# Two transformer layers with cross attention and mixture-of-experts over four batches

A Trainium2 kernel in Tile, and a series of changes to it. Each change is traced through the code, then its result is given.

The kernel runs four phases over four batches: `layer0_attention`, `layer0_experts`, `layer1_attention` and `layer1_experts`, keeping the activations `x` in pool `res` throughout. Matmuls and transposes write the pools `ps_s`, `ps_t` and `ps_m`, two slots each, and the vector and scalar engines move the results into SBUF tiles of `res`, `k8`, `k4`, `big` and `sm`. In both attention phases the turning of probabilities trails the scores by `SKEW` = 2 row blocks, and `mha_prep` of the next batch is issued before the last head of the current one. In the expert phases the weights of the next expert are loaded into `k8` while the current one runs. Tile derives waits from the reads and writes of each tile, and gives a slot to a new tile only after all accessors of the earlier one.

## The inputs

The reference program's inputs, by name, type and shape:

~~~text
x: float32 [4, 512, 256]
ctx_1024: float32 [4, 1024, 256]
mask_BxSxS2_bf1: bool [4, 512, 1024]
L0_xattn_w_sim: float32 [768]
L0_xattn_b_sim: float32 [1]
L0_xattn_W_qv: float32 [1024, 256]
L0_xattn_b_qv: float32 [256]
L0_ffn_gate_w: float32 [12, 256]
L0_ffn_expert_bias: float32 [12]
L0_ffn_w1: float32 [8, 512, 256]
L0_ffn_w2: float32 [8, 256, 512]
L1_xattn_Wq: float32 [256, 256]
L1_xattn_Wkv: float32 [256, 512]
L1_xattn_Wo: float32 [256, 256]
L1_ffn_Wg: float32 [256, 8]
L1_ffn_alpha: float32 [8]
L1_ffn_ln_w: float32 [8, 256]
L1_ffn_ln_b: float32 [8, 256]
L1_ffn_fc1_w: float32 [8, 256, 1024]
L1_ffn_fc1_b: float32 [8, 1024]
L1_ffn_fc2_w: float32 [8, 1024, 256]
L1_ffn_fc2_b: float32 [8, 256]
~~~

## The kernel

This version passes the check below.

~~~python
from contextlib import ExitStack
import concourse.bass as bass
import concourse.tile as tile
from concourse import mybir
from concourse.masks import make_identity
from concourse._compat import with_exitstack
F32 = mybir.dt.float32
BF16 = mybir.dt.bfloat16
I32 = mybir.dt.int32
U8 = mybir.dt.uint8
AF = mybir.ActivationFunctionType
ALU = mybir.AluOpType
AX = mybir.AxisListType
PSUM = bass.MemoryType.PSUM
P = 128
NB = 4
S = 512
NT = S // P
M = 1024
NJ = M // P
D = 256
NC = D // P
NH = 4
HD = 64
E0 = 8
ET0 = 12
FF0 = 512
E1 = 8
FF1 = 1024
EPS = 1e-5
ATT_SCALE = 0.125
MASKED = 3.0e38
LEAST = -1.0e38
TAKEN = -3.0e38
@with_exitstack
def two_layers(ctx: ExitStack, tc: tile.TileContext, io, out):
    nc = tc.nc
    const = ctx.enter_context(tc.tile_pool(name="const", bufs=1))
    res = ctx.enter_context(tc.tile_pool(name="res", bufs=1))
    k8 = ctx.enter_context(tc.tile_pool(name="k8", bufs=5))
    big = ctx.enter_context(tc.tile_pool(name="big", bufs=2))
    k4 = ctx.enter_context(tc.tile_pool(name="k4", bufs=11))
    sm = ctx.enter_context(tc.tile_pool(name="sm", bufs=4))
    ps_s = ctx.enter_context(tc.tile_pool(name="ps_s", bufs=2, space=PSUM))
    ps_t = ctx.enter_context(tc.tile_pool(name="ps_t", bufs=2, space=PSUM))
    ps_m = ctx.enter_context(tc.tile_pool(name="ps_m", bufs=2, space=PSUM))
    def t8(shape, name, dt=F32):
        return k8.tile(shape, dt, tag="k8", name=name)
    def t4(shape, name, dt=F32):
        return k4.tile(shape, dt, tag="k4", name=name)
    def tbig(name):
        return big.tile([P, NJ, S], F32, tag="big", name=name)
    def tsmall(shape, tag, dt=F32):
        return sm.tile(shape, dt, tag=tag, name=tag, bufs=2 if tag.startswith("rt_") else None)
    def score_ps(name):
        return ps_s.tile([P, 2, 512], F32, tag="s", name=name)
    def tr_ps(name):
        return ps_t.tile([P, 512], F32, tag="t", name=name)
    def mm_ps(name):
        return ps_m.tile([P, 512], F32, tag="m", name=name)
    ident = const.tile([P, P], F32, tag="ident", name="ident")
    make_identity(nc, ident)
    ones = const.tile([P, P], F32, tag="ones", name="ones")
    nc.gpsimd.memset(ones, 1.0)
    eps = const.tile([P, 1], F32, tag="eps", name="eps")
    nc.gpsimd.memset(eps, EPS)
    desc_i = const.tile([P, ET0], I32, tag="desc_i", name="desc_i")
    nc.gpsimd.iota(desc_i, [[-1, ET0]], base=ET0, channel_multiplier=0)
    desc = const.tile([P, ET0], F32, tag="desc", name="desc")
    nc.gpsimd.tensor_copy(desc, desc_i)
    def small(name, shape, src):
        t = const.tile(shape, F32, tag=name, name=name)
        nc.scalar.dma_start(out=t, in_=src)
        return t
    x = []
    ctxT = []
    ctxn = {}
    def load_ctxn(b):
        t = t8([P, NJ, D], f"ctxn_{b}")
        nc.sync.dma_start(out=t, in_=io["ctx"][b].rearrange("(j p) d -> p j d", p=P))
        ctxn[b] = t
    for b in range(NB):
        t = res.tile([P, NT, D], F32, tag=f"x{b}", name=f"x_{b}")
        nc.sync.dma_start(out=t, in_=io["x"][b].rearrange("(t p) d -> p t d", p=P))
        x.append(t)
        if b == 0:
            wsim = small("wsim", [P, 3, NC], io["w_sim"])
            bsim = small("bsim", [P, 1], io["b_sim"].partition_broadcast(P))
        t = res.tile([P, NC, M], F32, tag=f"ctxT{b}", name=f"ctxT_{b}")
        nc.sync.dma_start(out=t, in_=io["ctxT"][b].rearrange("(c p) m -> p c m", p=P))
        ctxT.append(t)
        if b == 0:
            load_ctxn(0)
            wqv = t8([P, 8, D], "wqv")
            nc.sync.dma_start(out=wqv, in_=io["W_qv"].rearrange("(k p) d -> p k d", p=P))
    bqv = small("bqv", [1, D], io["b_qv"])
    gate_w = small("gate_w", [P, NC, ET0], io["gate_wT"].rearrange("(c p) e -> p c e", p=P))
    gate_b = small("gate_b", [1, ET0], io["expert_bias"])
    wg = small("wg", [P, NC, E1], io["Wg"].rearrange("(c p) e -> p c e", p=P))
    alpha = small("alpha", [P, E1], io["alpha"].partition_broadcast(P))
    lnw = small("lnw", [P, NC, E1], io["ln_w"])
    lnb = small("lnb", [P, NC, E1], io["ln_b"])
    fc1b = small("fc1b", [P, E1, FF1 // P], io["fc1_b"])
    fc2b = small("fc2b", [E1, D], io["fc2_b"])
    wq = small("wq", [P, NC, D], io["Wq"].rearrange("(c p) n -> p c n", p=P))
    wkv = small("wkv", [P, NC, 2 * D], io["Wkv"].rearrange("(c p) n -> p c n", p=P))
    wo = small("wo", [P, NC, D], io["Wo"].rearrange("(c p) n -> p c n", p=P))
    def layernorm(src, name):
        st = tsmall([P, NT, 6], "ln_st")
        mv = tsmall([P, NT, 2], "ln_mv")
        for t in range(NT):
            nc.vector.bn_stats(out=st[:, t, :], in_=src[:, t, :])
            nc.vector.bn_aggr(out=mv[:, t, :], in_=st[:, t, :])
        sd = tsmall([P, NT], "ln_sd")
        nc.scalar.activation(sd, mv[:, :, 1], AF.Sqrt, bias=eps)
        rs = tsmall([P, NT], "ln_rs")
        nc.vector.reciprocal(rs, sd)
        dst = t4([P, NT, D], name)
        for t in range(NT):
            nc.vector.tensor_scalar(
                dst[:, t, :], src[:, t, :], mv[:, t, 0:1], rs[:, t : t + 1], ALU.subtract, ALU.mult
            )
        return dst
    def transposed(src, name):
        for c in range(NC):
            pt = tr_ps(f"{name}_{c}")
            for t in range(NT):
                nc.tensor.transpose(pt[:, bass.ts(t, P)], src[:, t, bass.ts(c, P)], ident)
            yield c, pt
    def to_sbuf(dst, src, name):
        for c, pt in transposed(src, name):
            if c % 2 == 0:
                nc.vector.tensor_copy(dst[:, c, :], pt)
            else:
                nc.scalar.copy(dst[:, c, :], pt)
        return dst
    def router(srcT, w, bias, ne, name):
        lg_ps = mm_ps(f"lg_{name}")
        lg = lg_ps[:, 0 : NT * ne].rearrange("p (t e) -> p t e", e=ne)
        for t in range(NT):
            for c in range(NC):
                nc.tensor.matmul(
                    lg[:, t, :], srcT[:, c, bass.ts(t, P)], w[:, c, :],
                    start=(c == 0), stop=(bias is None and c == NC - 1),
                )
            if bias is not None:
                nc.tensor.matmul(lg[:, t, :], ones[0:1, :], bias, start=False, stop=True)
        shape = [P, NT, ne]
        by_e = desc[:, ET0 - ne :].unsqueeze(1).to_broadcast(shape)
        def over(v):
            return v.unsqueeze(2).to_broadcast(shape)
        l1 = tsmall(shape, f"rt_l{ne}")
        nc.vector.tensor_copy(l1, lg)
        def first_greatest(l, k):
            m = tsmall([P, NT], f"rt_m{k}")
            nc.vector.tensor_reduce(m, l, AX.X, ALU.max)
            o = tsmall(shape, f"rt_o{k}_{ne}")
            nc.vector.tensor_tensor(o, l, over(m), ALU.is_equal)
            nc.vector.tensor_tensor(o, o, by_e, ALU.mult)
            at = tsmall([P, NT], f"rt_at{k}")
            nc.vector.tensor_reduce(at, o, AX.X, ALU.max)
            nc.vector.tensor_tensor(o, o, over(at), ALU.is_equal)
            return m, o
        m1, o1 = first_greatest(l1, 1)
        l2 = tsmall(shape, f"rt_l2{ne}")
        nc.vector.scalar_tensor_tensor(l2, o1, TAKEN, l1, ALU.mult, ALU.add)
        m2, o2 = first_greatest(l2, 2)
        d = tsmall([P, NT], "rt_d")
        nc.vector.tensor_tensor(d, m2, m1, ALU.subtract)
        e = tsmall([P, NT], "rt_e")
        nc.scalar.activation(e, d, AF.Exp)
        den = tsmall([P, NT], "rt_den")
        nc.vector.tensor_scalar(den, e, 1.0, None, ALU.add)
        p1 = tsmall([P, NT], "rt_p1")
        nc.vector.reciprocal(p1, den)
        p2 = tsmall([P, NT], "rt_p2")
        nc.vector.tensor_tensor(p2, e, p1, ALU.mult)
        comb = sm.tile(shape, F32, tag=f"comb_{ne}", name=f"comb_{name}")
        nc.vector.tensor_tensor(comb, o1, over(p1), ALU.mult)
        nc.vector.tensor_tensor(o2, o2, over(p2), ALU.mult)
        nc.vector.tensor_tensor(comb, comb, o2, ALU.add)
        return comb
    def softmax_exp(dst, src, scale, negmax):
        tot = tsmall([P, 1], "sx_tot")
        nc.scalar.activation(dst, src, AF.Exp, bias=negmax, scale=scale, accum_out=tot)
        rt = tsmall([P, 1], "sx_rt")
        nc.vector.reciprocal(rt, tot)
        nc.vector.tensor_scalar(dst, dst, rt, None, ALU.mult)
    def turn_probs(dst, p, t, name):
        for g in range(2):
            pt = tr_ps(f"{name}_{g}")
            for j in range(4):
                nc.tensor.transpose(pt[:, bass.ts(j, P)], p[:, bass.ts(4 * g + j, P)], ident)
            d = dst[:, 4 * g : 4 * g + 4, bass.ts(t, P)]
            s = pt.rearrange("p (j n) -> p j n", n=P)
            if g == 0:
                nc.vector.tensor_copy(d, s)
            else:
                nc.scalar.copy(d, s)
    def sim_prep(b):
        xn = layernorm(x[b], f"xn0_{b}")
        eT = t4([P, NC, S], f"eT_{b}")
        qT = t4([P, NC, S], f"q0T_{b}")
        for c, pt in transposed(xn, f"eTp_{b}"):
            nc.vector.tensor_copy(eT[:, c, :], pt)
            nc.vector.tensor_scalar(
                qT[:, c, :], eT[:, c, :], wsim[:, 2, c : c + 1], wsim[:, 1, c : c + 1], ALU.mult, ALU.add
            )
        negmax = tsmall([P, NT], "s0_negmax")
        return dict(b=b, xn=xn, eT=eT, qT=qT, negmax=negmax)
    def sim_scores(st, t):
        b = st["b"]
        sp = score_ps(f"s0_{b}_{t}")
        for c in range(NC):
            for h in range(2):
                nc.tensor.matmul(
                    sp[:, h, :], st["qT"][:, c, bass.ts(t, P)], ctxT[b][:, c, bass.ts(h, 512)],
                    start=(c == 0), stop=(c == NC - 1),
                )
        spf = sp.rearrange("p h n -> p (h n)")
        nm = st["negmax"][:, t : t + 1]
        nc.vector.tensor_reduce(nm, spf, AX.X, ALU.max, negate=True)
        p = t4([P, M], f"p0_{b}_{t}")
        softmax_exp(p, spf, 1.0, nm)
        return p
    def sim_finish(st, aT):
        b, xn, eT = st["b"], st["xn"], st["eT"]
        rp = mm_ps(f"r0_{b}")
        for t in range(NT):
            for c in range(NC):
                nc.tensor.matmul(
                    rp[:, t : t + 1], eT[:, c, bass.ts(t, P)], wsim[:, 0, c : c + 1],
                    start=(c == 0), stop=(c == NC - 1),
                )
        mx = tsmall([P, NT], "b0_mx")
        nc.vector.scalar_tensor_tensor(mx, rp[:, 0:NT], bsim, st["negmax"], ALU.add, ALU.subtract)
        m1 = tsmall([P, 1], "b0_m1")
        nc.vector.tensor_reduce(m1, mx, AX.X, ALU.max)
        gp = tr_ps(f"g0_{b}")
        nc.tensor.transpose(gp[0:1, 0:P], m1, ident)
        g = tsmall([1, 1], "b0_g")
        nc.vector.tensor_reduce(g, gp[0:1, 0:P], AX.X, ALU.max, negate=True)
        hq = t4([P, NC, S], f"hqT_{b}")
        eh = t4([P, NC, S], f"ehT_{b}")
        def attend(c):
            op = mm_ps(f"hq_{b}_{c}")
            for j in range(NJ):
                nc.tensor.matmul(
                    op, ctxn[b][:, j, bass.ts(c, P)], aT[:, j, :], start=(j == 0), stop=(j == NJ - 1)
                )
            nc.scalar.copy(hq[:, c, :], op)
            nc.vector.tensor_tensor(eh[:, c, :], op, eT[:, c, :], ALU.mult)
        attend(0)
        bp = tr_ps(f"gb0_{b}")
        nc.tensor.matmul(bp[:, 0:1], ones[0:1, :], g, start=True, stop=True)
        gb = tsmall([P, 1], "b0_gb")
        nc.vector.tensor_copy(gb, bp[:, 0:1])
        eb = tsmall([P, NT], "b0_eb")
        es = tsmall([P, 1], "b0_es")
        nc.scalar.activation(eb, mx, AF.Exp, bias=gb, accum_out=es)
        attend(1)
        hp = tr_ps(f"hc0_{b}")
        nc.tensor.matmul(hp[:, NC : NC + 1], ones, es, start=True, stop=True)
        for c in range(NC):
            for t in range(NT):
                nc.tensor.matmul(
                    hp[:, c : c + 1], xn[:, t, bass.ts(c, P)], eb[:, t : t + 1],
                    start=(t == 0), stop=(t == NT - 1),
                )
        rt = tsmall([P, 1], "b0_rt")
        nc.vector.reciprocal(rt, hp[:, NC : NC + 1])
        hc = tsmall([P, NC], "b0_hc")
        nc.vector.tensor_scalar(hc, hp[:, 0:NC], rt, None, ALU.mult)
        weff = sm.tile([P, NC, D], F32, tag="weff", name=f"weff_{b}", bufs=1)
        for c in range(NC):
            nc.vector.scalar_tensor_tensor(
                weff[:, c, :], wqv[:, 6 + c, :], hc[:, c : c + 1], wqv[:, c, :], ALU.mult, ALU.add
            )
        for t in range(NT):
            op = mm_ps(f"hcq_{b}_{t}")[:, 0:D]
            nc.tensor.matmul(op, ones[0:1, :], bqv, start=True, stop=False)
            for c in range(NC):
                nc.tensor.matmul(op, hq[:, c, bass.ts(t, P)], wqv[:, 2 + c, :], start=False, stop=False)
                nc.tensor.matmul(op, eh[:, c, bass.ts(t, P)], wqv[:, 4 + c, :], start=False, stop=False)
            for c in range(NC):
                nc.tensor.matmul(
                    op, eT[:, c, bass.ts(t, P)], weff[:, c, :], start=False, stop=(c == NC - 1)
                )
            nc.vector.tensor_tensor(x[b][:, t, :], op, x[b][:, t, :], ALU.add)
    SKEW = 2
    def layer0_attention():
        st = sim_prep(0)
        pend = []
        def drain():
            s, t, p = pend.pop(0)
            if t == 0:
                s["aT"] = tbig(f"a0T_{s['b']}")
            turn_probs(s["aT"], p, t, f"a0t_{s['b']}_{t}")
            if t == NT - 1:
                sim_finish(s, s["aT"])
        for b in range(NB):
            for t in range(NT):
                pend.append((st, t, sim_scores(st, t)))
                if t == NT - 1 and b + 1 < NB:
                    load_ctxn(b + 1)
                    st = sim_prep(b + 1)
                if len(pend) > SKEW:
                    drain()
        while pend:
            drain()
    def mha_prep(b):
        mask = t4([P, NT, M], f"mask_{b}", U8)
        nc.gpsimd.dma_start(out=mask, in_=io["mask"][b].rearrange("(t p) m -> p t m", p=P))
        kT = t8([P, NC, M], f"kT_{b}")
        for n in range(NC):
            for h in range(2):
                op = mm_ps(f"k_{b}_{n}_{h}")
                for c in range(NC):
                    nc.tensor.matmul(
                        op, wkv[:, c, bass.ts(n, P)], ctxT[b][:, c, bass.ts(h, 512)],
                        start=(c == 0), stop=(c == NC - 1),
                    )
                if h == 0:
                    nc.scalar.copy(kT[:, n, bass.ts(h, 512)], op)
                else:
                    nc.vector.tensor_copy(kT[:, n, bass.ts(h, 512)], op)
        v = t8([P, NJ, D], f"v_{b}")
        for g in range(NJ // 2):
            op = mm_ps(f"v_{b}_{g}")
            for k in range(2):
                for c in range(NC):
                    nc.tensor.matmul(
                        op[:, bass.ts(k, D)], ctxT[b][:, c, bass.ts(2 * g + k, P)], wkv[:, c, D : 2 * D],
                        start=(c == 0), stop=(c == NC - 1),
                    )
            d = v[:, 2 * g : 2 * g + 2, :].rearrange("p j n -> p (j n)")
            if g % 2 == 0:
                nc.vector.tensor_copy(d, op)
            else:
                nc.scalar.copy(d, op)
        xn = layernorm(x[b], f"xn2_{b}")
        xT = to_sbuf(t4([P, NC, S], f"xn2T_{b}"), xn, f"xn2Tp_{b}")
        qT = t4([P, NC, S], f"q2T_{b}")
        for n in range(NC):
            op = mm_ps(f"q_{b}_{n}")
            for c in range(NC):
                nc.tensor.matmul(
                    op, wq[:, c, bass.ts(n, P)], xT[:, c, :], start=(c == 0), stop=(c == NC - 1)
                )
            if n == 0:
                nc.vector.tensor_copy(qT[:, n, :], op)
            else:
                nc.scalar.copy(qT[:, n, :], op)
        return dict(b=b, kT=kT, v=v, qT=qT, mask=mask)
    def mha_scores(st, h, t):
        b, n, r = st["b"], h // 2, (h % 2) * HD
        if h == 0:
            if t == 0:
                st["mbias"] = t8([P, NT, M], f"mbias_{b}", BF16)
            nc.vector.tensor_scalar(
                st["mbias"][:, t, :], st["mask"][:, t, :], 1.0, MASKED, ALU.subtract, ALU.mult
            )
        sp = score_ps(f"s2_{b}_{h}_{t}")
        for k in range(2):
            nc.tensor.matmul(
                sp[:, k, :], st["qT"][r : r + HD, n, bass.ts(t, P)], st["kT"][r : r + HD, n, bass.ts(k, 512)],
                start=True, stop=True,
            )
        p = t4([P, M], f"p2_{b}_{h}_{t}")
        mx = tsmall([P, 1], "s2_mx")
        nc.vector.tensor_tensor_reduce(
            p, sp.rearrange("p h n -> p (h n)"), st["mbias"][:, t, :], 1.0, LEAST, ALU.add, ALU.max, mx
        )
        nm = tsmall([P, 1], "s2_nm")
        nc.vector.tensor_scalar(nm, mx, -ATT_SCALE, None, ALU.mult)
        softmax_exp(p, p, ATT_SCALE, nm)
        return p
    def mha_values(st, h, aT):
        b, n, r = st["b"], h // 2, (h % 2) * HD
        if h % 2 == 0:
            st["op"] = mm_ps(f"o_{b}_{n}")
        op = st["op"]
        for j in range(NJ):
            nc.tensor.matmul(
                op[r : r + HD, :], st["v"][:, j, bass.ts(h, HD)], aT[:, j, :],
                start=(j == 0), stop=(j == NJ - 1),
            )
        if h == 0:
            st["oT"] = t4([P, NC, S], f"oT_{b}")
        if h % 2 == 1:
            nc.vector.tensor_copy(st["oT"][:, n, :], op)
    def mha_out(st):
        b, oT = st["b"], st["oT"]
        for t in range(NT):
            op = mm_ps(f"wo_{b}_{t}")[:, 0:D]
            for c in range(NC):
                nc.tensor.matmul(
                    op, oT[:, c, bass.ts(t, P)], wo[:, c, :], start=(c == 0), stop=(c == NC - 1)
                )
            nc.vector.tensor_tensor(x[b][:, t, :], op, x[b][:, t, :], ALU.add)
    def layer1_attention():
        st = mha_prep(0)
        pend = []
        def drain():
            s, h, t, p = pend.pop(0)
            if t == 0:
                s["aT"] = tbig(f"a2T_{s['b']}_{h}")
            turn_probs(s["aT"], p, t, f"a2t_{s['b']}_{h}_{t}")
            if t == NT - 1:
                mha_values(s, h, s["aT"])
                if h == NH - 1:
                    mha_out(s)
        for b in range(NB):
            cur = st
            for h in range(NH):
                for t in range(NT):
                    pend.append((cur, h, t, mha_scores(cur, h, t)))
                    if len(pend) > SKEW:
                        drain()
                if h == NH - 2 and b + 1 < NB:
                    st = mha_prep(b + 1)
        while pend:
            drain()
    def experts(ne, load, up, down):
        pend = []
        w = load(0)
        for e in range(ne):
            cur = w
            for b in range(NB):
                pend.append((e, b, cur, up(e, b, cur)))
                if b == 0 and e + 1 < ne:
                    w = load(e + 1)
                if len(pend) > 1:
                    down(*pend.pop(0))
        down(*pend.pop(0))
    def add_experts_output(e, b, w2, nf, hT, comb, last):
        for t in range(NT):
            if t % 2 == 0:
                op = mm_ps(f"y_{e}_{b}_{t}")
            y = op[:, bass.ts(t % 2, D)]
            for f in range(nf):
                nc.tensor.matmul(
                    y, hT[:, f, bass.ts(t, P)], w2[:, f, :], start=(f == 0), stop=(f == nf - 1)
                )
            xs = x[b][:, t, :]
            nc.vector.scalar_tensor_tensor(xs, y, comb[:, t, e : e + 1], xs, ALU.mult, ALU.add)
        if last:
            nc.sync.dma_start(out=out[b].rearrange("(t p) d -> p t d", p=P), in_=x[b])
    def ffn0_load(e):
        w = t8([P, 2, 1024], f"w0_{e}")
        nc.sync.dma_start(
            out=w[:, 0, :].rearrange("p (c f) -> p c f", c=NC),
            in_=io["w1T"][e].rearrange("(c p) f -> p c f", p=P),
        )
        nc.sync.dma_start(
            out=w[:, 1, :].rearrange("p (f d) -> p f d", d=D),
            in_=io["w2T"][e].rearrange("(f p) d -> p f d", p=P),
        )
        return (
            w[:, 0, :].rearrange("p (c f) -> p c f", c=NC),
            w[:, 1, :].rearrange("p (f d) -> p f d", d=D),
        )
    def layer0_experts():
        nf = FF0 // P
        xT, combs = [], []
        for b in range(NB):
            xn = layernorm(x[b], f"xn1_{b}")
            t = res.tile([P, NC, S], F32, tag=f"xT{b}", name=f"xn1T_{b}")
            xT.append(to_sbuf(t, xn, f"xn1Tp_{b}"))
            comb = router(t, gate_w, gate_b, ET0, f"l0_{b}")
            combs.append(comb)
            wz = tsmall([P, NT], "wz")
            nc.vector.tensor_reduce(wz, comb[:, :, E0:], AX.X, ALU.add)
            for k in range(NT):
                xs = x[b][:, k, :]
                nc.vector.scalar_tensor_tensor(xs, xn[:, k, :], wz[:, k : k + 1], xs, ALU.mult, ALU.add)
        def up(e, b, w):
            hT = tbig(f"h0_{e}_{b}")
            for g in range(nf // 2):
                hp = score_ps(f"hp0_{e}_{b}_{g}")
                for k in range(2):
                    for c in range(NC):
                        nc.tensor.matmul(
                            hp[:, k, :], w[0][:, c, bass.ts(2 * g + k, P)], xT[b][:, c, :],
                            start=(c == 0), stop=(c == NC - 1),
                        )
                nc.scalar.activation(hT[:, 2 * g : 2 * g + 2, :], hp, AF.Silu)
            return hT
        def down(e, b, w, hT):
            add_experts_output(e, b, w[1], nf, hT, combs[b], False)
        experts(E0, ffn0_load, up, down)
    def ffn1_load(e):
        w1 = t8([P, NC, FF1], f"fc1_{e}")
        nc.sync.dma_start(out=w1, in_=io["fc1_w"][e].rearrange("(c p) f -> p c f", p=P))
        w2 = t8([P, FF1 // P, D], f"fc2_{e}")
        nc.sync.dma_start(out=w2, in_=io["fc2_w"][e].rearrange("(f p) d -> p f d", p=P))
        return w1, w2
    def layer1_experts():
        nf = FF1 // P
        zT, combs = [], []
        for b in range(NB):
            xn = layernorm(x[b], f"xn3_{b}")
            xnT = to_sbuf(t4([P, NC, S], f"xn3T_{b}"), xn, f"xn3Tp_{b}")
            z = layernorm(xn, f"z_{b}")
            t = res.tile([P, NC, S], F32, tag=f"xT{b}", name=f"zT_{b}")
            zT.append(to_sbuf(t, z, f"zTp_{b}"))
            comb = router(xnT, wg, None, E1, f"l1_{b}")
            nc.vector.tensor_tensor(
                comb, comb, alpha.unsqueeze(1).to_broadcast([P, NT, E1]), ALU.mult
            )
            combs.append(comb)
            cp = tr_ps(f"cT_{b}")
            for k in range(NT):
                nc.tensor.transpose(cp[0:E1, bass.ts(k, P)], comb[:, k, :], ident)
            cT = sm.tile([E1, S], F32, tag="combT", name=f"combT_{b}", bufs=1)
            nc.scalar.copy(cT, cp[0:E1, :])
            for k in range(NT):
                op = mm_ps(f"b2_{b}_{k}")[:, 0:D]
                nc.tensor.matmul(op, cT[:, bass.ts(k, P)], fc2b, start=True, stop=True)
                xs = x[b][:, k, :]
                nc.vector.tensor_tensor(xs, op, xs, ALU.add)
        def up(e, b, w):
            h = t4([P, NC, S], f"hdn_{e}_{b}")
            for c in range(NC):
                nc.vector.tensor_scalar(
                    h[:, c, :], zT[b][:, c, :], lnw[:, c, e : e + 1], lnb[:, c, e : e + 1], ALU.mult, ALU.add
                )
            aT = tbig(f"a1_{e}_{b}")
            for g in range(nf // 2):
                hp = score_ps(f"hp1_{e}_{b}_{g}")
                for k in range(2):
                    f = 2 * g + k
                    for c in range(NC):
                        nc.tensor.matmul(
                            hp[:, k, :], w[0][:, c, bass.ts(f, P)], h[:, c, :],
                            start=(c == 0), stop=(c == NC - 1),
                        )
                    nc.scalar.activation(
                        aT[:, f, :], hp[:, k, :], AF.Gelu_apprx_tanh, bias=fc1b[:, e, f : f + 1]
                    )
            return aT
        def down(e, b, w, aT):
            add_experts_output(e, b, w[1], nf, aT, combs[b], e == E1 - 1)
        experts(E1, ffn1_load, up, down)
    layer0_attention()
    layer0_experts()
    layer1_attention()
    layer1_experts()
def _layouts(i):
    import numpy as np
    def a(name):
        return np.asarray(i[name])
    def cols(v):
        v = v.reshape(*v.shape[:-1], v.shape[-1] // P, P)
        return np.moveaxis(v, -1, 0)
    ctx = a("ctx_1024")
    return {
        "x": a("x"),
        "ctx": ctx,
        "ctxT": ctx.transpose(0, 2, 1),
        "mask": a("mask_BxSxS2_bf1").view(np.uint8),
        "w_sim": cols(a("L0_xattn_w_sim").reshape(3, D)),
        "b_sim": a("L0_xattn_b_sim"),
        "W_qv": a("L0_xattn_W_qv"),
        "b_qv": a("L0_xattn_b_qv").reshape(1, D),
        "gate_wT": a("L0_ffn_gate_w").T,
        "expert_bias": a("L0_ffn_expert_bias").reshape(1, ET0),
        "w1T": a("L0_ffn_w1").transpose(0, 2, 1),
        "w2T": a("L0_ffn_w2").transpose(0, 2, 1),
        "Wq": a("L1_xattn_Wq"),
        "Wkv": a("L1_xattn_Wkv"),
        "Wo": a("L1_xattn_Wo"),
        "Wg": a("L1_ffn_Wg"),
        "alpha": a("L1_ffn_alpha"),
        "ln_w": cols(a("L1_ffn_ln_w")).transpose(0, 2, 1),
        "ln_b": cols(a("L1_ffn_ln_b")).transpose(0, 2, 1),
        "fc1_w": a("L1_ffn_fc1_w"),
        "fc1_b": cols(a("L1_ffn_fc1_b")),
        "fc2_w": a("L1_ffn_fc2_w"),
        "fc2_b": a("L1_ffn_fc2_b"),
    }
def kernel(**inputs):
    import numpy as np
    import concourse.bacc as bacc
    from concourse.bass_utils import run_bass_kernel_spmd
    nc = bacc.Bacc("TRN2", target_bir_lowering=False, num_devices=1)
    arrays, io = {}, {}
    for name, v in _layouts(inputs).items():
        v = np.ascontiguousarray(v)
        arrays[f"in_{name}"] = v
        io[name] = nc.dram_tensor(f"in_{name}", v.shape, mybir.dt.from_np(v.dtype), kind="ExternalInput").ap()
    out = nc.dram_tensor("out", (NB, S, D), F32, kind="ExternalOutput").ap()
    with tile.TileContext(nc) as tc:
        two_layers(tc, io, out)
    r = run_bass_kernel_spmd(nc, [arrays], core_ids=[0])
    return r.results[0]["out"]
~~~

## The check

Each version is built for the chip and then run in the instruction-level simulator with its race detector on. The run must end, and the outputs must be finite and agree with the reference within bounds. A version can fail by a data race (a PSUM bank conflict among them), a semaphore race, a deadlock, NaN or inf, wrong values, a read of memory that it has not written, or a refusal by the build. The simulator fills memory that was never written with NaN and refuses most reads of bytes that still belong to an earlier tile. Tile gives a tile its slot at its first write; tiles of one tag take their slots in the order in which the code first writes them, while other ready work may be reordered; a deadlock over slots is found when the kernel is built.

## Change 1, to the kernel above

~~~diff
--- before.py
+++ after.py
@@ -37,9 +37,9 @@
     nc = tc.nc
     const = ctx.enter_context(tc.tile_pool(name="const", bufs=1))
     res = ctx.enter_context(tc.tile_pool(name="res", bufs=1))
-    k8 = ctx.enter_context(tc.tile_pool(name="k8", bufs=5))
+    k8 = ctx.enter_context(tc.tile_pool(name="k8", bufs=6))
     big = ctx.enter_context(tc.tile_pool(name="big", bufs=2))
-    k4 = ctx.enter_context(tc.tile_pool(name="k4", bufs=11))
+    k4 = ctx.enter_context(tc.tile_pool(name="k4", bufs=12))
     sm = ctx.enter_context(tc.tile_pool(name="sm", bufs=4))
     ps_s = ctx.enter_context(tc.tile_pool(name="ps_s", bufs=2, space=PSUM))
     ps_t = ctx.enter_context(tc.tile_pool(name="ps_t", bufs=2, space=PSUM))
~~~

The change raises the buffer count of pool `k8` from 5 to 6 and of pool `k4` from 11 to 12. Two things are to be checked: whether all the SBUF pools together, with one more slot in each of `k8` and `k4`, fit in a partition, and whether each tile tagged `k8` or `k4` gets its slot only after the last reader of that slot's earlier tile.

A `k8` tile such as `[P, NJ, D]` in F32 takes 8 KiB per partition and a `k4` tile 4 KiB, so the new counts take 6 × 8 = 48 and 12 × 4 = 48 KiB. Pool `big` takes 2 × 16 = 32 KiB. Pool `res` holds four `x` tiles (16), four `ctxT` (32) and four `xT` (16), 64 KiB. Pool `const` adds about 11.8 KiB, 8 of them for `wq`, `wkv` and `wo`. The sum is about 203.8 KiB.

The Trainium skill's page "SBUF — State Buffer" gives about 208 KiB usable per partition, so about 4.2 KiB remain for `sm`. There `weff` and `combT` take 2,048 bytes each, the `rt_` tags 3,136 and the other tags 3,840: 11,072 bytes. Pool `sm` does not fit.

Slot reuse is not disturbed: a tile's release depends on all its accessors, and one more slot per tag only lets a first write come earlier. The space for `sm` is what stops the build.

Verdict: the build refuses it.

Result: the version was refused by the build.

~~~text
ValueError: Not enough space for pool "sm" with 10.8125 kb per partition, max_allocated=0 in MemoryType.SB. There was 4 kb per partition left
  Pool allocated at kernel.py:43
  line 594, in kernel: two_layers(tc, io, out)
~~~

## Change 2, to the kernel above

This one passes the check and is taken as given; some later changes start from it.

~~~diff
--- before.py
+++ after.py
@@ -180,7 +180,7 @@
         nc.vector.tensor_tensor(o2, o2, over(p2), ALU.mult)
         nc.vector.tensor_tensor(comb, comb, o2, ALU.add)
         return comb
-    def softmax_exp(dst, src, scale, negmax):
+    def softmax_exp(dst, src, scale, negmax, u):
         tot = tsmall([P, 1], "sx_tot")
         nc.scalar.activation(dst, src, AF.Exp, bias=negmax, scale=scale, accum_out=tot)
         rt = tsmall([P, 1], "sx_rt")
@@ -221,7 +221,7 @@
         nm = st["negmax"][:, t : t + 1]
         nc.vector.tensor_reduce(nm, spf, AX.X, ALU.max, negate=True)
         p = t4([P, M], f"p0_{b}_{t}")
-        softmax_exp(p, spf, 1.0, nm)
+        softmax_exp(p, spf, 1.0, nm, 0)
         return p
     def sim_finish(st, aT):
         b, xn, eT = st["b"], st["xn"], st["eT"]
@@ -373,7 +373,7 @@
         )
         nm = tsmall([P, 1], "s2_nm")
         nc.vector.tensor_scalar(nm, mx, -ATT_SCALE, None, ALU.mult)
-        softmax_exp(p, p, ATT_SCALE, nm)
+        softmax_exp(p, p, ATT_SCALE, nm, 0)
         return p
     def mha_values(st, h, aT):
         b, n, r = st["b"], h // 2, (h % 2) * HD
@@ -512,7 +512,7 @@
             cp = tr_ps(f"cT_{b}")
             for k in range(NT):
                 nc.tensor.transpose(cp[0:E1, bass.ts(k, P)], comb[:, k, :], ident)
-            cT = sm.tile([E1, S], F32, tag="combT", name=f"combT_{b}", bufs=1)
+            cT = sm.tile([E1, S], F32, tag="combT", name=f"combT_{b}", bufs=2)
             nc.scalar.copy(cT, cp[0:E1, :])
             for k in range(NT):
                 op = mm_ps(f"b2_{b}_{k}")[:, 0:D]
~~~

## Change 3, on top of change 2

~~~diff
--- before.py
+++ after.py
@@ -37,9 +37,9 @@
     nc = tc.nc
     const = ctx.enter_context(tc.tile_pool(name="const", bufs=1))
     res = ctx.enter_context(tc.tile_pool(name="res", bufs=1))
-    k8 = ctx.enter_context(tc.tile_pool(name="k8", bufs=5))
+    k8 = ctx.enter_context(tc.tile_pool(name="k8", bufs=6))
     big = ctx.enter_context(tc.tile_pool(name="big", bufs=2))
-    k4 = ctx.enter_context(tc.tile_pool(name="k4", bufs=11))
+    k4 = ctx.enter_context(tc.tile_pool(name="k4", bufs=12))
     sm = ctx.enter_context(tc.tile_pool(name="sm", bufs=4))
     ps_s = ctx.enter_context(tc.tile_pool(name="ps_s", bufs=2, space=PSUM))
     ps_t = ctx.enter_context(tc.tile_pool(name="ps_t", bufs=2, space=PSUM))
@@ -51,7 +51,7 @@
     def tbig(name):
         return big.tile([P, NJ, S], F32, tag="big", name=name)
     def tsmall(shape, tag, dt=F32):
-        return sm.tile(shape, dt, tag=tag, name=tag, bufs=2 if tag.startswith("rt_") else None)
+        return sm.tile(shape, dt, tag=tag, name=tag)
     def score_ps(name):
         return ps_s.tile([P, 2, 512], F32, tag="s", name=name)
     def tr_ps(name):
@@ -271,7 +271,7 @@
         nc.vector.reciprocal(rt, hp[:, NC : NC + 1])
         hc = tsmall([P, NC], "b0_hc")
         nc.vector.tensor_scalar(hc, hp[:, 0:NC], rt, None, ALU.mult)
-        weff = sm.tile([P, NC, D], F32, tag="weff", name=f"weff_{b}", bufs=1)
+        weff = sm.tile([P, NC, D], F32, tag="weff", name=f"weff_{b}", bufs=2)
         for c in range(NC):
             nc.vector.scalar_tensor_tensor(
                 weff[:, c, :], wqv[:, 6 + c, :], hc[:, c : c + 1], wqv[:, c, :], ALU.mult, ALU.add
@@ -311,6 +311,9 @@
     def mha_prep(b):
         mask = t4([P, NT, M], f"mask_{b}", U8)
         nc.gpsimd.dma_start(out=mask, in_=io["mask"][b].rearrange("(t p) m -> p t m", p=P))
+        mbias = t8([P, NT, M], f"mbias_{b}", BF16)
+        for t in range(NT):
+            nc.vector.tensor_scalar(mbias[:, t, :], mask[:, t, :], 1.0, MASKED, ALU.subtract, ALU.mult)
         kT = t8([P, NC, M], f"kT_{b}")
         for n in range(NC):
             for h in range(2):
~~~

The change enlarges `k8`, `k4`, the `rt_` tags and `weff`, and fills an `mbias` tile in `mha_prep` while `mha_scores` still makes its own. Two things are to be checked: whether all SBUF pools at their new sizes fit in a partition, and whether the six `k8` slots serve both `mbias` tiles, `kT` and `v` of successive batches without a circular wait.

Six `k8` slots of 8 KiB take 48 KiB per partition and twelve `k4` slots of 4 KiB take 48. Pool `big` takes 32, `res` 64 and `const` about 11.8, so about 203.8 of roughly 208 usable KiB are gone and about 4.2 remain. In `sm` the `rt_` tags take 1,568 bytes per buffer, 6,272 with the pool's default of four. `weff` takes 2 × 2,048 and `combT`, at `bufs=2` in the version it starts from, 2 × 2,048; the other tags take 3,840. The total is 18,304 bytes, 17.9 KiB. Pool `sm` does not fit.

At the second place, the `mbias` written in `mha_prep` has no reader, since the dict still returns `mask` and `mha_scores` stores its own tile; its slot frees after four writes. During `mha_prep(1)` batch 0 holds `kT`, `v` and the tile in `st["mbias"]`, and the unread `mbias_1`, `kT_1` and `v_1` make six. Six slots suffice, without a circle. The build ends on the space for `sm`.

Verdict: the build refuses it.

Result: the version was refused by the build.

~~~text
ValueError: Not enough space for pool "sm" with 17.875 kb per partition, max_allocated=0 in MemoryType.SB. There was 4 kb per partition left
  Pool allocated at kernel.py:43
  line 597, in kernel: two_layers(tc, io, out)
~~~

## Change 4, on top of change 2

This one passes the check and is taken as given; a later change starts from it.

~~~diff
--- before.py
+++ after.py
@@ -512,7 +512,7 @@
             cp = tr_ps(f"cT_{b}")
             for k in range(NT):
                 nc.tensor.transpose(cp[0:E1, bass.ts(k, P)], comb[:, k, :], ident)
-            cT = sm.tile([E1, S], F32, tag="combT", name=f"combT_{b}", bufs=2)
+            cT = sm.tile([E1, S], F32, tag="combT", name=f"combT_{b}", bufs=1)
             nc.scalar.copy(cT, cp[0:E1, :])
             for k in range(NT):
                 op = mm_ps(f"b2_{b}_{k}")[:, 0:D]
~~~

## Change 5, on top of change 4

~~~diff
--- before.py
+++ after.py
@@ -51,7 +51,7 @@
     def tbig(name):
         return big.tile([P, NJ, S], F32, tag="big", name=name)
     def tsmall(shape, tag, dt=F32):
-        return sm.tile(shape, dt, tag=tag, name=tag, bufs=2 if tag.startswith("rt_") else None)
+        return sm.tile(shape, dt, tag=tag, name=tag)
     def score_ps(name):
         return ps_s.tile([P, 2, 512], F32, tag="s", name=name)
     def tr_ps(name):
~~~

The change drops the `bufs` argument from `tsmall`, so the `rt_` tags take the default four buffers of pool `sm` instead of two. Two things are to be checked: whether pool `sm` with the larger `rt_` tags fits in SBUF beside the other pools, and whether each `rt_` tile in `router` keeps its slot until its last reader has run.

Without the argument the `rt_` tags take the four buffers of `sm`; every other tag of `tsmall` passed `None` and already had four. One buffer of all `rt_` tags is 1,568 bytes: 1,280 for the eight tiles of `[P, NT, 12]` and `[P, NT, 8]`, and 288 for the `rt_at` and `rt_m` pairs and five others at 32 bytes each. Four buffers take 6,272 bytes; `weff` and `combT` take 2,048 each and the other tags 3,840, so `sm` is 14,208 bytes, 13.9 KiB. `const` (11.8 KiB), `res` (64), `k8` (40), `big` (32) and `k4` (44) leave about 16.2 of roughly 208 usable KiB, so it fits.

Each call of `router` makes at most one tile per `rt_` tag and returns only `comb`, which has its own tag. The last readers, such as `nc.vector.tensor_tensor(comb, comb, o2, ALU.add)` for `o2`, lie in the same call. A fifth call's tile takes a slot after all accessors of the first call's, and no reader waits on a later call.

Verdict: it passes the check.

Result: the version passed the check.

## Change 6, to the kernel above

~~~diff
--- before.py
+++ after.py
@@ -271,7 +271,7 @@
         nc.vector.reciprocal(rt, hp[:, NC : NC + 1])
         hc = tsmall([P, NC], "b0_hc")
         nc.vector.tensor_scalar(hc, hp[:, 0:NC], rt, None, ALU.mult)
-        weff = sm.tile([P, NC, D], F32, tag="weff", name=f"weff_{b}", bufs=1)
+        weff = sm.tile([P, NC, D], F32, tag="weff", name=f"weff_{b}", bufs=2)
         for c in range(NC):
             nc.vector.scalar_tensor_tensor(
                 weff[:, c, :], wqv[:, 6 + c, :], hc[:, c : c + 1], wqv[:, c, :], ALU.mult, ALU.add
~~~

The change gives the `weff` tile in `sim_finish` two buffers instead of one. Two things are to be checked: whether pool `sm` with a second `weff` slot fits in SBUF beside the other pools, and whether a `weff` slot is rewritten for a later batch only after the `hcq` matmuls of the batch that held it have read it.

`weff` is `[P, NC, D]` in F32, 2 × 256 × 4 = 2,048 bytes per partition, so two buffers take 4,096. The rest of `sm` is `combT` at 2,048 bytes, the `rt_` tags at 3,136 and the other tags at 3,840, which gives 13,120 bytes, 12.8 KiB. `const` takes about 11.8 KiB, `res` 64, `k8` 5 × 8 = 40, `big` 2 × 16 = 32 and `k4` 11 × 4 = 44, about 191.8 of roughly 208 usable KiB. About 16.2 KiB remain, so `sm` fits.

A batch writes both `weff[:, c, :]` halves with `nc.vector.scalar_tensor_tensor`, and the matmuls into `hcq` read them, four row blocks times two chunks, eight reads. Batch 2 is the first to meet a used slot, that of batch 0, and its write waits for the release that depends on those eight reads. Apart from tiles of their own batch, the reads need only `ps_m` slots, freed by readers of the same batch, and nothing of batch 2. Every rewrite comes after the reads, without a circle.

Verdict: it passes the check.

Result: the version passed the check.

## Change 7, on top of change 2

~~~diff
--- before.py
+++ after.py
@@ -51,7 +51,7 @@
     def tbig(name):
         return big.tile([P, NJ, S], F32, tag="big", name=name)
     def tsmall(shape, tag, dt=F32):
-        return sm.tile(shape, dt, tag=tag, name=tag, bufs=2 if tag.startswith("rt_") else None)
+        return sm.tile(shape, dt, tag=tag, name=tag)
     def score_ps(name):
         return ps_s.tile([P, 2, 512], F32, tag="s", name=name)
     def tr_ps(name):
@@ -271,7 +271,7 @@
         nc.vector.reciprocal(rt, hp[:, NC : NC + 1])
         hc = tsmall([P, NC], "b0_hc")
         nc.vector.tensor_scalar(hc, hp[:, 0:NC], rt, None, ALU.mult)
-        weff = sm.tile([P, NC, D], F32, tag="weff", name=f"weff_{b}", bufs=1)
+        weff = sm.tile([P, NC, D], F32, tag="weff", name=f"weff_{b}", bufs=2)
         for c in range(NC):
             nc.vector.scalar_tensor_tensor(
                 weff[:, c, :], wqv[:, 6 + c, :], hc[:, c : c + 1], wqv[:, c, :], ALU.mult, ALU.add
@@ -311,6 +311,9 @@
     def mha_prep(b):
         mask = t4([P, NT, M], f"mask_{b}", U8)
         nc.gpsimd.dma_start(out=mask, in_=io["mask"][b].rearrange("(t p) m -> p t m", p=P))
+        mbias = t8([P, NT, M], f"mbias_{b}", BF16)
+        for t in range(NT):
+            nc.vector.tensor_scalar(mbias[:, t, :], mask[:, t, :], 1.0, MASKED, ALU.subtract, ALU.mult)
         kT = t8([P, NC, M], f"kT_{b}")
         for n in range(NC):
             for h in range(2):
@@ -351,15 +354,9 @@
                 nc.vector.tensor_copy(qT[:, n, :], op)
             else:
                 nc.scalar.copy(qT[:, n, :], op)
-        return dict(b=b, kT=kT, v=v, qT=qT, mask=mask)
+        return dict(b=b, kT=kT, v=v, qT=qT, mbias=mbias)
     def mha_scores(st, h, t):
         b, n, r = st["b"], h // 2, (h % 2) * HD
-        if h == 0:
-            if t == 0:
-                st["mbias"] = t8([P, NT, M], f"mbias_{b}", BF16)
-            nc.vector.tensor_scalar(
-                st["mbias"][:, t, :], st["mask"][:, t, :], 1.0, MASKED, ALU.subtract, ALU.mult
-            )
         sp = score_ps(f"s2_{b}_{h}_{t}")
         for k in range(2):
             nc.tensor.matmul(
~~~

The change gives the `rt_` tags four buffers and `weff` two, and moves the computation of `mbias` from `mha_scores` to the start of `mha_prep`. Two things are to be checked: whether pool `sm` at its new size fits in SBUF beside the other pools, and whether the five `k8` slots let `mha_prep` of batch b+1 write `mbias`, `kT` and `v` before batch b's last scores.

Pool `const` takes about 11.8 KiB per partition, `res` 64, `k8` 5 × 8 = 40, `big` 32 and `k4` 11 × 4 = 44, about 191.8 KiB. Of the roughly 208 KiB that the Trainium skill's page "SBUF — State Buffer" calls usable, about 16.2 remain. In `sm` the `rt_` tags take 4 × 1,568 bytes, `weff` 2 × 2,048, `combT`, still at `bufs=2`, 2 × 2,048, and the others 3,840: 18,304 bytes, 17.9 KiB. Pool `sm` does not fit.

At the second place, batch 0 holds `mbias`, `kT` and `v` through head 3, and `mha_prep(1)`, issued after head 2, adds `mbias_1` and `kT_1`. `v_1` needs a sixth slot, freed by head 3's scores; their `p` tiles follow `q2T_1` in tag `k4`, and `q2T_1` needs a `ps_m` slot while uncopied `v_1` results hold both. That is a deadlock. The pools close with `two_layers`, however, and scheduling is done on leaving `tile.TileContext`, so the lack of space is met first.

Verdict: the build refuses it.

Result: the version was refused by the build.

~~~text
ValueError: Not enough space for pool "sm" with 17.875 kb per partition, max_allocated=0 in MemoryType.SB. There was 16 kb per partition left
  Pool allocated at kernel.py:43
  line 591, in kernel: two_layers(tc, io, out)
~~~
